# A change to a kernel

A Trainium2 kernel in Tile for eight cores. Each change is traced through the code before it is run; then its result is given, and at the end why.

## The inputs

From the reference program:

~~~python
kernel_name = 'mk_xattn_ffn_d1_seqx_r4_f4103c'
~~~

The reference program's inputs, by name, type and shape, before any split over the cores:

~~~text
x: bfloat16 [4, 512, 512]
ctx_512: bfloat16 [4, 512, 128]
L0_xattn_W_k: bfloat16 [128, 128]
L0_xattn_b_k: bfloat16 [128]
L0_xattn_ln_gamma: bfloat16 [512]
L0_xattn_ln_beta: bfloat16 [512]
L0_ffn_Wg: bfloat16 [8, 512]
L0_ffn_W1: bfloat16 [8, 352, 512]
L0_ffn_W2: bfloat16 [8, 352, 512]
L0_ffn_W3: bfloat16 [8, 512, 352]
~~~

## The kernel

This version passes the check below.

~~~python
from contextlib import ExitStack
import concourse.bass as bass
from concourse import mybir
from concourse.libnrt import (
    TRN2_NUM_CORES_PER_NODE,
    CoreAddress,
    get_dma_mask_from_physical,
    logical_to_physical_core_id,
)
from concourse.masks import make_identity
BF = mybir.dt.bfloat16
F32 = mybir.dt.float32
ALU = mybir.AluOpType
ACTF = mybir.ActivationFunctionType
AX = mybir.AxisListType
C = 48
NJ = C // 16
HS = [(0, 128), (128, 128), (256, 96)]
GROUP = [list(range(8))]
def input_shard_spec():
    return {
        "x": (("core_a", "core_b"), "hbm", None),
        "ctx_512": (("core_a", "core_b"), None, None),
    }
def kernel(tc, ins, outs):
    nc = tc.nc
    x, ctx = ins["x"], ins["ctx_512"]
    wk, gam, bet = ins["L0_xattn_W_k"], ins["L0_xattn_ln_gamma"], ins["L0_xattn_ln_beta"]
    wg, w1, w2, w3 = (ins["L0_ffn_" + n] for n in ("Wg", "W1", "W2", "W3"))
    out = outs[0]
    with tc.sbuf_pool(name="sb", bufs=1) as sb, ExitStack() as stack, tc.sbuf_pool(name="wk", bufs=2) as wp, \
            tc.psum_pool(name="ps", bufs=2) as ps:
        ctxn = sb.tile([128, 4, 128], BF, name="ctxn")
        nc.sync.dma_start(out=ctxn[:], in_=ctx[0].rearrange("(p c) d -> p c d", c=4))
        xin = sb.tile([128, 2, 512], BF, name="xin")
        xv = x[0].rearrange("(t p) d -> p t d", p=128)
        nc.scalar.dma_start(out=xin[:, 0], in_=xv[:, 0])
        wkn = sb.tile([128, 128], BF, name="wkn")
        nc.sync.dma_start(out=wkn[:], in_=wk[:, :])
        nc.scalar.preload_act_table_set("exp_and_others")
        nc.sync.dma_start(out=xin[:, 1], in_=xv[:, 1])
        gb = sb.tile([128, 2, 512], BF, name="gb")
        nc.sync.dma_start(out=gb[:, 0], in_=gam[:].partition_broadcast(128))
        nc.sync.dma_start(out=gb[:, 1], in_=bet[:].partition_broadcast(128))
        wgn = sb.tile([8, 512], BF, name="wgn")
        nc.sync.dma_start(out=wgn[:], in_=wg[:, :])
        wr = [sb.tile([128, 3, 512], BF, name=f"wr{i}") for i in range(2)]
        w3r = sb.tile([128, 4, 352], BF, name="w3r")
        def load_expert(e, wr, w3r):
            one = bass.ds(e, 1)
            for i, w in enumerate((w1, w2)):
                nc.sync.dma_start(out=wr[i][:, 0:2], in_=w[one, 0:256].rearrange("e (i p) d -> p (e i) d", p=128))
                nc.sync.dma_start(out=wr[i][:96, 2], in_=w[one, 256:352].rearrange("e p d -> (e p) d"))
            nc.sync.dma_start(out=w3r[:], in_=w3[one].rearrange("e (k p) h -> p (e k) h", p=128))
        load_expert(nc.sync.partition_id(), wr, w3r)
        idb = sb.tile([128, 128], BF, name="idb")
        make_identity(nc, idb[:])
        mean = sb.tile([128, 128], BF, name="mean")
        nc.vector.memset(mean[:], 1.0 / 512)
        flag = sb.tile([1, 9], mybir.dt.int32, name="flag")
        wsrc = sb.tile([128, 512], BF, name="wsrc")
        nc.vector.memset(wsrc[:], 0.0)
        mhalf = sb.tile([128, 1], F32, name="mhalf")
        nc.gpsimd.memset(mhalf[:], -0.5)
        tri = sb.tile([128, 128], BF, name="tri")
        nc.gpsimd.memset(tri[:], 1.0)
        nc.gpsimd.affine_select(out=tri[:], in_=tri[:], compare_op=ALU.is_gt, fill=0.0, base=0,
                                pattern=[[1, 128]], channel_multiplier=-1)
        iota = sb.tile([128, C], BF, name="iota")
        nc.gpsimd.iota(iota[:], pattern=[[1, C]], base=1, channel_multiplier=0,
                       allow_small_or_imprecise_dtypes=True)
        def pst(shape, dt, tag):
            return ps.tile(shape, dt, tag=tag, name=tag)
        def copy(eng, dst, src):
            if eng is nc.scalar:
                eng.copy(dst, src)
            else:
                eng.tensor_copy(dst, src)
        cc = sb.tile([128, 4, 128], BF, name="cc")
        am = sb.tile([128, 128], BF, name="am")
        cT = sb.tile([128, 4, 128], BF, name="cT")
        bT = sb.tile([128, 4, 128], BF, name="bT")
        bTg = sb.tile([128, 4, 128], BF, name="bTg")
        wgh = sb.tile([128, 2, 4, 8], BF, name="wgh")
        xTs = [sb.tile([128, 4, 128], BF, name=f"xT{t}") for t in range(2)]
        def cp(row):
            return row.rearrange("q (p c) -> q c p", c=4)
        def warm(n, cols=256):
            w_ps = pst([128, 512], F32, "y")
            for _ in range(n):
                nc.tensor.matmul(w_ps[:, :cols], lhsT=mean[:], rhs=wsrc[:, :cols], start=True, stop=True)
        def x_t(t):
            xt_ps = pst([128, 4, 128], BF, "tp")
            for c in range(4):
                nc.tensor.transpose(xt_ps[:, c], xin[:, t, c::4], idb[:])
            nc.scalar.copy(xTs[t][:], xt_ps[:])
        def keys():
            cT_ps = pst([128, 4, 128], BF, "tp")
            for c in range(4):
                nc.tensor.transpose(cT_ps[:, c], ctxn[:, c], idb[:])
            mc_ps = pst([128, 1], F32, "y")
            for c in range(4):
                nc.tensor.matmul(mc_ps[:], lhsT=ctxn[:, c], rhs=mean[:, 0:1], start=(c == 0), stop=(c == 3))
            m_ps = pst([128, 128], F32, "y")
            for c in range(4):
                nc.tensor.matmul(m_ps[:], lhsT=mean[:], rhs=ctxn[:, c], start=(c == 0), stop=(c == 3))
            mc = sb.tile([128, 1], F32, name="mc")
            nc.vector.tensor_copy(mc[:], mc_ps[:])
            nc.vector.tensor_scalar(cT[:], cT_ps[:], mc[:], None, ALU.subtract)
            nc.vector.tensor_tensor(cc[:], ctxn[:], m_ps[:].unsqueeze(1).broadcast_to([128, 4, 128]), ALU.subtract)
            T0.bn()
            a_ps = pst([128, 128], F32, "y")
            nc.tensor.matmul(a_ps[:], lhsT=wkn[:], rhs=wkn[:], start=True, stop=True)
            nc.scalar.copy(am[:], a_ps[:])
            x_t(0)
            b_ps = pst([128, 512], F32, "b")
            nc.tensor.matmul(b_ps[:], lhsT=am[:], rhs=cT[:].rearrange("d c p -> d (c p)"), start=True, stop=True)
            router_t()
            bv = b_ps[:].rearrange("d (c p) -> d c p", c=4)
            nc.scalar.copy(bT[:], bv)
            nc.vector.tensor_mul(bTg[:], bv, cp(gb[:, 0]))
        wgr = sb.tile([128, 4, 8], BF, name="wgr")
        def router_t():
            wg_ps = pst([128, 4, 8], BF, "tp")
            for c in range(4):
                nc.tensor.transpose(wg_ps[:, c], wgn[:, c::4], idb[:8, :8])
            nc.vector.tensor_copy(wgr[:], wg_ps[:])
        def router_w():
            wm_ps = pst([128, 8], F32, "y")
            for c in range(4):
                nc.tensor.matmul(wm_ps[:], lhsT=mean[:], rhs=wgr[:, c], start=(c == 0), stop=(c == 3))
            wgc = sb.tile([128, 4, 8], F32, name="wgc")
            nc.vector.tensor_tensor(wgc[:], wgr[:], wm_ps[:].unsqueeze(1).broadcast_to([128, 4, 8]), ALU.subtract)
            nc.vector.tensor_copy(wgh[:, 0], wgc[:])
            nc.vector.tensor_tensor(wgh[:, 1], wgc[:], wgh[:, 0], ALU.subtract)
        xr = [sb.tile([128, 8, 4, C], BF, name=f"xr{t}") for t in range(2)]
        yr = [sb.tile([128, NJ, 512], BF, name=f"yr{t}") for t in range(2)]
        oall = [sb.tile([128, 8, 512], BF, name=f"oall{t}") for t in range(2)]
        for t in range(2):
            nc.gpsimd.memset(oall[t][:].bitcast(F32), 0.0)
        cl = stack.enter_context(tc.collective(
            replica_groups=GROUP, sems=6, shared_outs=[b[:] for b in (*xr, *yr, *oall)]))
        def rsqrt(out, var, eps):
            nc.gpsimd.tensor_scalar(out[:], var[:], eps, None, ALU.add)
            nc.gpsimd.tensor_tensor(out[:], out[:], mhalf[:], ALU.pow)
        class Tok:
            def __init__(self, t):
                self.t = t
                self.xT, self.xi = xTs[t], xin[:, t]
            def new(self, name, shape, dt=F32):
                setattr(self, name, sb.tile(shape, dt, name=f"{name}_{self.t}"))
                return getattr(self, name)
            def bn(self):
                st, mv = self.new("st", [128, 6]), self.new("mv", [128, 2])
                nc.vector.bn_stats(st[:], self.xi)
                nc.vector.bn_aggr(mv[:], st[:])
                nc.vector.tensor_scalar(self.new("eb", [128, 1])[:], mv[:, 1:2], 512e-6, 512e-6 * 1e-5,
                                        ALU.mult, ALU.add)
                nc.vector.tensor_scalar(self.new("nm2", [128, 1])[:], mv[:, 0:1], -1.0, -1.0 / 512,
                                        ALU.mult, ALU.add)
            def u(self):
                u_ps = pst([128, 128], F32, "y")
                for c in range(4):
                    nc.tensor.matmul(u_ps[:], lhsT=cc[:, c], rhs=self.xT[:, c], start=(c == 0), stop=(c == 3))
                nc.scalar.copy(self.new("us", [128, 128], BF)[:], u_ps[:])
            def s(self):
                self.s_ps, self.g_ps = pst([128, 512], F32, "a"), pst([128, 512], F32, "b")
                for dst, m in ((self.s_ps, bT), (self.g_ps, bTg)):
                    nc.tensor.matmul(dst[:], lhsT=self.us[:], rhs=m[:].rearrange("d c p -> d (c p)"),
                                     start=True, stop=True)
            def sx(self):
                sx_ps = pst([128, 8], F32, "y")
                for i in range(2):
                    for c in range(4):
                        nc.tensor.matmul(sx_ps[:], lhsT=self.xT[:, c], rhs=wgh[:, i, c],
                                         start=(i + c == 0), stop=(i + c == 4))
                nc.vector.tensor_copy(self.new("sxs", [128, 8])[:], sx_ps[:])
            def sq(self):
                junk, ssq = self.new("junk", [128, 512], BF), self.new("ssq", [128, 1])
                nc.scalar.activation(junk[:], self.s_ps[:], ACTF.Square, scale=512 ** -0.5, accum_out=ssq[:])
                rsqrt(self.new("rs", [128, 1]), ssq, self.eb[:])
            def center(self):
                nc.gpsimd.tensor_scalar(self.new("xc", [128, 512])[:], self.xi, self.nm2[:], None, ALU.add)
            def z(self):
                nc.vector.scalar_tensor_tensor(self.new("zs", [128, 4, 128])[:],
                                               self.g_ps[:].rearrange("t (c p) -> t c p", c=4), self.rs[:],
                                               cp(gb[:, 1]), ALU.mult, ALU.add)
            def mx(self):
                nc.vector.tensor_reduce(self.new("nmx", [128, 1])[:], self.zs[:].rearrange("t c p -> t (c p)"),
                                        AX.X, ALU.max, negate=True)
            def ex(self):
                nc.scalar.activation(self.new("es", [128, 4, 128], BF)[:], self.zs[:], ACTF.Exp, bias=self.nmx[:],
                                     accum_out=self.new("den", [128, 1])[:])
            def et(self):
                self.et_ps = pst([128, 4, 128], BF, "tp")
                for c in range(4):
                    nc.tensor.transpose(self.et_ps[:, c], self.es[:, c], idb[:])
            def x1(self):
                ri = self.new("ri", [128, 1])
                nc.vector.reciprocal(ri[:], self.den[:])
                x1 = self.new("xs1", [128, 512])
                nc.vector.scalar_tensor_tensor(cp(x1[:]), self.es[:], ri[:], cp(self.xc[:]), ALU.mult, ALU.add)
            def se(self, eng):
                eT = self.new("eT", [128, 4, 128], BF)
                copy(eng, eT[:], self.et_ps[:])
                self.se_ps = pst([128, 8], F32, "y")
                for c in range(4):
                    nc.tensor.matmul(self.se_ps[:], lhsT=eT[:, c], rhs=wgh[:, 0, c], start=(c == 0), stop=(c == 3))
            def sq2(self):
                ssq = self.new("ssq2", [128, 1])
                nc.scalar.activation(self.junk[:], self.xs1[:], ACTF.Square, scale=512 ** -0.5, accum_out=ssq[:])
                rsqrt(self.new("r2", [128, 1]), ssq, 1e-5)
            def xn(self):
                xn = self.new("xns", [128, 512], BF)
                for k in (slice(0, 256), slice(256, 512)):
                    nc.scalar.mul(xn[:, k], self.xs1[:, k], self.r2[:])
            def sc(self):
                sc, m8, sel = self.new("scs", [128, 8]), self.new("m8", [128, 8]), self.new("sel", [128, 8], BF)
                nc.vector.scalar_tensor_tensor(sc[:], self.se_ps[:], self.ri[:], self.sxs[:], ALU.mult, ALU.add)
                nc.vector.max(m8[:], sc[:])
                nc.vector.tensor_scalar(sel[:], sc[:], m8[:, 1:2], None, ALU.is_ge)
                self.rk_ps = pst([128, 8], F32, "y")
                nc.tensor.matmul(self.rk_ps[:], lhsT=tri[:], rhs=sel[:], start=True, stop=True)
            def scm(self):
                nc.vector.tensor_scalar(self.new("scd", [128, 8])[:], self.scs[:], self.m8[:, 0:1], None, ALU.subtract)
            def p(self, eng):
                rp = self.new("rp", [128, 8])
                nc.vector.scalar_tensor_tensor(rp[:], self.rk_ps[:], 1.0, self.sel[:], ALU.add, ALU.mult)
                eng.tensor_tensor(self.new("P", [128, 8, C], BF)[:],
                                  iota[:].unsqueeze(1).broadcast_to([128, 8, C]),
                                  rp[:].unsqueeze(2).broadcast_to([128, 8, C]), ALU.is_equal)
            def ee(self):
                nc.scalar.activation(self.new("ees", [128, 8])[:], self.scd[:], ACTF.Exp, scale=self.r2[:])
            def d(self, ks, tags):
                xs = self.xs if ks[0] else self.new("xs", [128, 8, 4, C], BF)
                for k, tag in zip(ks, tags):
                    d_ps = pst([128, 8, C], F32, tag)
                    nc.tensor.matmul(d_ps[:], lhsT=self.xns[:, k * 128:(k + 1) * 128], rhs=self.P[:],
                                     start=True, stop=True)
                    copy(nc.vector if k % 2 else nc.scalar, xs[:, :, k], d_ps[:])
                if ks[-1] < 3:
                    return
                recv, dst = cl.sems[self.t], xr[self.t]
                n = cl.remote_dma_broadcast_einops(dst[:], xs[:], remote_sem=recv, rearrange="R p S k c -> S p R k c")
                cl.wait_inc(recv, n, acquire=[dst[:]])
            def gate(self):
                wu, wsm, w = self.new("wu", [128, 8]), self.new("wsm", [128, 1]), self.new("w", [128, 8])
                nc.vector.scalar_tensor_tensor(wu[:], self.ees[:], 1.0, self.sel[:], ALU.mult, ALU.mult,
                                               accum_out=wsm[:])
                nc.vector.reciprocal(wsm[:], wsm[:])
                nc.vector.tensor_scalar(w[:], wu[:], wsm[:], 0.5, ALU.mult, ALU.mult)
            def pwm(self, eng):
                eng.tensor_tensor(self.new("pw", [128, NJ, 8, 16], BF)[:],
                                  self.P[:].rearrange("p e (j c) -> p j e c", j=NJ),
                                  self.w[:].unsqueeze(1).unsqueeze(3).broadcast_to([128, NJ, 8, 16]), ALU.mult)
            def gate_t(self, eng):
                pt_ps = pst([128, NJ, 128], BF, "tp")
                for j in range(NJ):
                    nc.tensor.transpose(pt_ps[:, j], self.pw[:, j].rearrange("p e c -> p (e c)"), idb[:])
                copy(eng, self.new("pwT", [128, NJ, 128], BF)[:], pt_ps[:])
        wT = [sb.tile([128, 4, 352], BF, name=f"wT{i}") for i in range(2)]
        w3T = sb.tile([128, 3, 512], BF, name="w3T")
        def w12(i, m, eng, wr=wr, wT=wT):
            h0, hs = HS[i]
            t_ps = pst([128, 4, 128], BF, "tp")
            for k in range(4):
                nc.tensor.transpose(t_ps[:, k, :hs], wr[m][:hs, i, k * 128:(k + 1) * 128], idb[:hs, :hs])
            copy(eng, wT[m][:, :, h0:h0 + hs], t_ps[:, :, :hs])
        def w3t(i, eng, w3r=w3r, w3T=w3T):
            h0, hs = HS[i]
            t_ps = pst([128, 4, 128], BF, "tp")
            for k in range(4):
                nc.tensor.transpose(t_ps[:hs, k], w3r[:, k, h0:h0 + hs], idb[:])
            copy(eng, w3T[:hs, i], t_ps[:hs].rearrange("p a b -> p (a b)"))
        def glu(out, a, b, tmp):
            nc.scalar.activation(tmp[:, 0], a, ACTF.Tanh, scale=0.5)
            nc.vector.scalar_tensor_tensor(tmp[:, 1], tmp[:, 0], 1.0, a, ALU.add, ALU.mult)
            nc.vector.tensor_mul(out, tmp[:, 1], b)
        def steps(f, n):
            for _ in range(n):
                next(f, None)
        def count():
            c_ps = pst([1, 16], F32, "y")
            for t in range(2):
                nc.tensor.matmul(c_ps[:, t * 8:(t + 1) * 8], lhsT=mean[:, 0:1], rhs=T[t].sel[:], start=True, stop=True)
            over = sb.tile([1, 16], F32, name="over")
            nc.vector.tensor_scalar(over[:], c_ps[:], C / 512, None, ALU.is_gt)
            nc.vector.tensor_tensor(flag[:, 1:9], over[:, 0:8], over[:, 8:16], ALU.max)
            nc.vector.tensor_reduce(flag[:, 0:1], over[:], AX.X, ALU.max)
        def overflow():
            with tc.If(any_over > 0):
                xT2 = sb.tile([128, 4, 2, 128], BF, name="xT2")
                wo = [sb.tile([128, 8], F32, name=f"wo{t}") for t in range(2)]
                for t in range(2):
                    nc.vector.scalar_tensor_tensor(wo[t][:], T[t].rp[:], C + 0.5, T[t].w[:], ALU.is_gt, ALU.mult)
                    x_ps = pst([128, 4, 128], BF, "tp")
                    for k in range(4):
                        nc.tensor.transpose(x_ps[:, k], T[t].xns[:, k * 128:(k + 1) * 128], idb[:])
                    nc.vector.tensor_copy(xT2[:, :, t], x_ps[:])
                wr2 = [sb.tile([128, 3, 512], BF, name=f"wr2{i}") for i in range(2)]
                w3r2 = sb.tile([128, 4, 352], BF, name="w3r2")
                wT2 = [sb.tile([128, 4, 352], BF, name=f"wT2{i}") for i in range(2)]
                w3T2 = sb.tile([128, 3, 512], BF, name="w3T2")
                hT2 = sb.tile([128, 3, 256], BF, name="hT2")
                sg2 = sb.tile([128, 2, 256], F32, name="sg2")
                with tc.For_i(0, 8, 1) as e:
                    with tc.If(nc.values_load(flag[0:1, bass.ds(e + 1, 1)], min_val=0, max_val=1) > 0):
                        load_expert(e, wr2, w3r2)
                        for i in range(3):
                            w12(i, 0, nc.scalar, wr2, wT2)
                            w12(i, 1, nc.vector, wr2, wT2)
                            w3t(i, nc.vector, w3r2, w3T2)
                        for i, (h0, hs) in enumerate(HS):
                            ab = pst([128, 512], F32, "a"), pst([128, 512], F32, "b")
                            for dst, m in zip(ab, wT2):
                                for k in range(4):
                                    nc.tensor.matmul(dst[:hs, :256], lhsT=m[:, k, h0:h0 + hs],
                                                     rhs=xT2[:, k].rearrange("p t c -> p (t c)"),
                                                     start=(k == 0), stop=(k == 3))
                            glu(hT2[:hs, i], ab[0][:hs, :256], ab[1][:hs, :256], sg2[:hs])
                        for t in range(2):
                            y_ps = pst([128, 512], F32, "y")
                            for i, (h0, hs) in enumerate(HS):
                                nc.tensor.matmul(y_ps[:], lhsT=hT2[:hs, i, t * 128:(t + 1) * 128], rhs=w3T2[:hs, i],
                                                 start=(i == 0), stop=(i == 2))
                            nc.vector.scalar_tensor_tensor(T[t].xs1[:], y_ps[:], wo[t][:, bass.ds(e, 1)], T[t].xs1[:],
                                                           ALU.mult, ALU.add)
        def ffn(t):
            hT = wp.tile([128, 3, 8 * C], BF, name="hT")
            xv = xr[t][:].rearrange("p r k (j c) -> p k j r c", j=NJ)
            for i, (h0, hs) in enumerate(HS):
                a_ps = pst([128, 8 * C], F32, "a")
                b_ps = pst([128, 8 * C], F32, "b")
                for dst, m in ((a_ps, 0), (b_ps, 1)):
                    yield
                    for k in range(4):
                        nc.tensor.matmul(dst[:hs], lhsT=wT[m][:, k, h0:h0 + hs], rhs=xv[:, k],
                                         start=(k == 0), stop=(k == 3))
                glu(hT[:hs, i], a_ps[:hs], b_ps[:hs], wp.tile([128, 2, 8 * C], F32, name="sg")[:hs])
            yield
            ys = wp.tile([128, NJ, 512], BF, name="ys")
            for j in range(NJ):
                y_ps = pst([128, 512], F32, "y")
                for i, (h0, hs) in enumerate(HS):
                    nc.tensor.matmul(y_ps[:], lhsT=hT[:hs, i, j * 128:(j + 1) * 128], rhs=w3T[:hs, i],
                                     start=(i == 0), stop=(i == 2))
                if j % 2:
                    nc.vector.tensor_copy(ys[:, j], y_ps[:])
                else:
                    nc.scalar.copy(ys[:, j], y_ps[:])
            recv = cl.sems[2 + t]
            n = cl.remote_dma_broadcast_einops(
                yr[t][:].rearrange_multi_partition("(r c) j d -> r c j d", c=16),
                ys[:].rearrange_multi_partition("(s c) j d -> s c j d", c=16), remote_sem=recv,
                rearrange="R S c j d -> S R c j d")
            cl.wait_inc(recv, n, acquire=[yr[t][:]])
        def gather(dst, src, recv):
            for arm in tc.SwitchCoreId([mybir.EngineType.Pool], n=TRN2_NUM_CORES_PER_NODE):
                chip = arm.logical - arm.logical % 8
                addr = [CoreAddress.from_physical(logical_to_physical_core_id(chip + r, arm.node_id_4))
                        for r in range(8)]
                phys = [logical_to_physical_core_id(chip + r, arm.node_id_4) for r in range(8)]
                me = arm.logical % 8
                cl.remote_dma(dst[:, me], src[:], remote_sem=recv, pid=addr[0].pnc, routing_id=addr[0].rid,
                              dma_engine_mask=get_dma_mask_from_physical(phys[me], phys[0]))
                if me == 0:
                    n = sum(bin(get_dma_mask_from_physical(p, phys[0])).count("1") for p in phys)
                    cl.wait_inc(recv, n, acquire=[dst[:]])
        def combine(t):
            f_ps = pst([128, 512], F32, "y")
            for j in range(NJ):
                nc.tensor.matmul(f_ps[:], lhsT=T[t].pwT[:, j], rhs=yr[t][:, j], start=(j == 0), stop=(j == NJ - 1))
            fo = wp.tile([128, 512], BF, name="fo")
            nc.vector.scalar_tensor_tensor(fo[:], f_ps[:], T[t].nm2[:], T[t].xs1[:], ALU.subtract, ALU.add)
            gather(oall[t], fo, cl.sems[4 + t])
            ov = out.rearrange("b (h t p) d -> t p (b h) d", h=2, t=2)[t]
            nc.sync.dma_start(out=ov[:, 0:4], in_=oall[t][:, 0:4])
            nc.sync.dma_start(out=ov[:, 4:8], in_=oall[t][:, 4:8])
        V, A = nc.vector, nc.scalar
        T0, T1 = T = [Tok(0), Tok(1)]
        F0, F1 = ffn(0), ffn(1)
        stack.enter_context(tc.manual_schedule(
            engines={mybir.EngineType.PE, mybir.EngineType.Activation, mybir.EngineType.DVE}))
        G = nc.gpsimd
        warm(8)
        keys()
        T0.u()
        x_t(1)
        router_w()
        T0.s()
        T0.sq()
        T1.u()
        T1.bn()
        T0.center()
        T0.z()
        w12(0, 0, A)
        w12(0, 1, A)
        T1.s()
        T0.mx()
        T0.sx()
        T1.sx()
        warm(5)
        T0.ex()
        T1.sq()
        T1.center()
        T0.et()
        warm(5)
        T0.x1()
        T0.se(V)
        warm(4)
        T0.sq2()
        T0.sc()
        warm(5)
        T0.xn()
        T0.p(V)
        T1.z()
        T0.d((0, 1, 2, 3), "abab")
        T1.mx()
        T0.scm()
        T0.ee()
        T1.ex()
        w12(1, 0, A)
        w12(1, 1, V)
        warm(8)
        T1.et()
        T1.x1()
        w12(2, 0, A)
        steps(F0, 2)
        T1.se(V)
        T1.sq2()
        w12(2, 1, V)
        steps(F0, 1)
        T1.sc()
        T1.xn()
        T1.p(V)
        steps(F0, 2)
        T1.scm()
        T1.ee()
        w3t(0, A)
        T1.d((0, 1), "yy")
        w3t(1, A)
        w3t(2, V)
        steps(F0, 1)
        T1.d((2, 3), "yy")
        count()
        steps(F0, 1)
        T0.gate()
        T1.gate()
        T0.pwm(G)
        T1.pwm(G)
        any_over = nc.values_load(flag[0:1, 0:1], min_val=0, max_val=1)
        steps(F0, 1)
        overflow()
        steps(F1, 4)
        T0.gate_t(V)
        T1.gate_t(V)
        combine(0)
        steps(F1, 4)
        combine(1)
~~~

## The check

Each version is built for the chip and then run in the instruction-level simulator with its race detector on. The run must end, and the outputs must be finite and agree with the reference within bounds. A version can fail by a data race, a semaphore race, a deadlock, NaN or inf, wrong values, a read of memory that it has not written, or a refusal by the build. The simulator fills memory that was never written with NaN and refuses most reads of bytes that still belong to an earlier tile. Tile gives a tile its slot at its first write; tiles of one tag take their slots in the order in which the code first writes them, while other ready work may be reordered; a deadlock over slots is found when the kernel is built. The race detector takes semaphore waits and drains, with what follows from them, as order. Queue order serves between TensorE's matmuls and transposes, except in the row-tile case below; on another engine it does not order a compute instruction's write after an earlier compute instruction's read, whatever the distance. It also counts as data races, when nothing orders them, two engines on one PSUM bank and 32-partition quadrant, reads included; two matmuls from different row tiles of one tiling mode into one bank and quadrant; and two Pool instructions in which different Q7 cores both read or both write the same 16 partitions, the cores being counted from each operand's start partition. A wait on an engine's compute instruction covers its earlier compute instructions. Most reads of SBUF or PSUM bytes last written under another tensor's name are refused, padding included.

## Change 1, to the kernel above

~~~diff
--- before.py
+++ after.py
@@ -37,7 +37,7 @@
         nc.scalar.dma_start(out=xin[:, 0], in_=xv[:, 0])
         wkn = sb.tile([128, 128], BF, name="wkn")
         nc.sync.dma_start(out=wkn[:], in_=wk[:, :])
-        nc.scalar.preload_act_table_set("exp_and_others")
+        nc.scalar.preload_act_table_set("natural_log_exp_and_others")
         nc.sync.dma_start(out=xin[:, 1], in_=xv[:, 1])
         gb = sb.tile([128, 2, 512], BF, name="gb")
         nc.sync.dma_start(out=gb[:, 0], in_=gam[:].partition_broadcast(128))
@@ -140,7 +140,13 @@
             nc.gpsimd.memset(oall[t][:].bitcast(F32), 0.0)
         cl = stack.enter_context(tc.collective(
             replica_groups=GROUP, sems=6, shared_outs=[b[:] for b in (*xr, *yr, *oall)]))
-        def rsqrt(out, var, eps):
+        eps2 = sb.tile([128, 1], F32, name="eps2")
+        nc.vector.memset(eps2[:], 1e-5)
+        def rsqrt(out, var, eps, eng):
+            if eng is nc.scalar:
+                nc.scalar.activation(out[:], var[:], ACTF.Ln, bias=eps)
+                nc.scalar.activation(out[:], out[:], ACTF.Exp, scale=-0.5)
+                return
             nc.gpsimd.tensor_scalar(out[:], var[:], eps, None, ALU.add)
             nc.gpsimd.tensor_tensor(out[:], out[:], mhalf[:], ALU.pow)
         class Tok:
@@ -178,7 +184,7 @@
             def sq(self):
                 junk, ssq = self.new("junk", [128, 512], BF), self.new("ssq", [128, 1])
                 nc.scalar.activation(junk[:], self.s_ps[:], ACTF.Square, scale=512 ** -0.5, accum_out=ssq[:])
-                rsqrt(self.new("rs", [128, 1]), ssq, self.eb[:])
+                rsqrt(self.new("rs", [128, 1]), ssq, self.eb[:], nc.scalar)
             def center(self):
                 nc.gpsimd.tensor_scalar(self.new("xc", [128, 512])[:], self.xi, self.nm2[:], None, ALU.add)
             def z(self):
@@ -206,10 +212,10 @@
                 self.se_ps = pst([128, 8], F32, "y")
                 for c in range(4):
                     nc.tensor.matmul(self.se_ps[:], lhsT=eT[:, c], rhs=wgh[:, 0, c], start=(c == 0), stop=(c == 3))
-            def sq2(self):
+            def sq2(self, eng):
                 ssq = self.new("ssq2", [128, 1])
                 nc.scalar.activation(self.junk[:], self.xs1[:], ACTF.Square, scale=512 ** -0.5, accum_out=ssq[:])
-                rsqrt(self.new("r2", [128, 1]), ssq, 1e-5)
+                rsqrt(self.new("r2", [128, 1]), ssq, eps2[:], eng)
             def xn(self):
                 xn = self.new("xns", [128, 512], BF)
                 for k in (slice(0, 256), slice(256, 512)):
@@ -231,13 +237,13 @@
                                   rp[:].unsqueeze(2).broadcast_to([128, 8, C]), ALU.is_equal)
             def ee(self):
                 nc.scalar.activation(self.new("ees", [128, 8])[:], self.scd[:], ACTF.Exp, scale=self.r2[:])
-            def d(self, ks, tags):
+            def d(self, ks, tags, engs):
                 xs = self.xs if ks[0] else self.new("xs", [128, 8, 4, C], BF)
-                for k, tag in zip(ks, tags):
+                for k, tag, eng in zip(ks, tags, engs):
                     d_ps = pst([128, 8, C], F32, tag)
                     nc.tensor.matmul(d_ps[:], lhsT=self.xns[:, k * 128:(k + 1) * 128], rhs=self.P[:],
                                      start=True, stop=True)
-                    copy(nc.vector if k % 2 else nc.scalar, xs[:, :, k], d_ps[:])
+                    copy(eng, xs[:, :, k], d_ps[:])
                 if ks[-1] < 3:
                     return
                 recv, dst = cl.sems[self.t], xr[self.t]
@@ -329,14 +335,15 @@
             hT = wp.tile([128, 3, 8 * C], BF, name="hT")
             xv = xr[t][:].rearrange("p r k (j c) -> p k j r c", j=NJ)
             for i, (h0, hs) in enumerate(HS):
-                a_ps = pst([128, 8 * C], F32, "a")
-                b_ps = pst([128, 8 * C], F32, "b")
+                a_ps, b_ps = (pst([128, 8 * C], F32, n) for n in "ab")
+                tmp = wp.tile([128, 2, 8 * C], F32, name="sg")
                 for dst, m in ((a_ps, 0), (b_ps, 1)):
                     yield
                     for k in range(4):
                         nc.tensor.matmul(dst[:hs], lhsT=wT[m][:, k, h0:h0 + hs], rhs=xv[:, k],
                                          start=(k == 0), stop=(k == 3))
-                glu(hT[:hs, i], a_ps[:hs], b_ps[:hs], wp.tile([128, 2, 8 * C], F32, name="sg")[:hs])
+                yield
+                glu(hT[:hs, i], a_ps[:hs], b_ps[:hs], tmp[:hs])
             yield
             ys = wp.tile([128, NJ, 512], BF, name="ys")
             for j in range(NJ):
@@ -408,13 +415,14 @@
         T0.x1()
         T0.se(V)
         warm(4)
-        T0.sq2()
+        T0.sq2(A)
         T0.sc()
         warm(5)
         T0.xn()
+        nc.scalar.preload_act_table_set("exp_and_others")
         T0.p(V)
         T1.z()
-        T0.d((0, 1, 2, 3), "abab")
+        T0.d((0, 1, 2, 3), "abab", (A, V, A, V))
         T1.mx()
         T0.scm()
         T0.ee()
@@ -427,33 +435,35 @@
         w12(2, 0, A)
         steps(F0, 2)
         T1.se(V)
-        T1.sq2()
+        T1.sq2(G)
+        steps(F0, 1)
+        T1.sc()
         w12(2, 1, V)
         steps(F0, 1)
-        T1.sc()
         T1.xn()
         T1.p(V)
+        steps(F0, 1)
+        T1.d((0, 1), "yy", (A, A))
         steps(F0, 2)
+        w3t(0, A)
         T1.scm()
         T1.ee()
-        w3t(0, A)
-        T1.d((0, 1), "yy")
+        T1.d((2, 3), "yy", (A, V))
         w3t(1, A)
         w3t(2, V)
-        steps(F0, 1)
-        T1.d((2, 3), "yy")
+        steps(F0, 2)
+        T0.gate()
+        T0.pwm(G)
+        T1.gate()
+        T1.pwm(G)
         count()
-        steps(F0, 1)
-        T0.gate()
-        T1.gate()
-        T0.pwm(G)
-        T1.pwm(G)
         any_over = nc.values_load(flag[0:1, 0:1], min_val=0, max_val=1)
         steps(F0, 1)
         overflow()
-        steps(F1, 4)
+        steps(F1, 5)
         T0.gate_t(V)
         T1.gate_t(V)
+        steps(F1, 2)
         combine(0)
-        steps(F1, 4)
+        steps(F1, 9)
         combine(1)
~~~

### Trace

1. Hunks in order.
 - The preload names `natural_log_exp_and_others`.
 - `eps2` [128,1] F32 is new and memset on VectorE. `rsqrt` takes `eng`; its ScalarE form is Ln with bias, then Exp with scale -0.5, in place.
 - `sq` uses ScalarE for `rs`. `sq2(eng)` passes `eps2[:]`.
 - `d` takes a list of copy engines.
 - `ffn` names its sg tile `tmp` earlier and gains a `yield` before `glu`.
 - The main sequence has `T0.sq2(A)`, a preload of `exp_and_others` after `T0.xn()`, `T1.sq2(G)`, and moved `steps`, `sc`, `d`, `scm`, `w3t`, gates and `count`. The F1 steps become 5, 2 and 9.

2. Operands of the new rsqrt. `activation(out[:], var[:], ACTF.Ln, bias=eps)` gets `self.eb[:]` or `eps2[:]`, both [128,1] F32 in SBUF, which is the per-partition pointer form that ScalarE takes. `eb` is written in `bn` by `tensor_scalar(self.new("eb", ...))`. T0.bn runs inside `keys()` before `T0.sq()`; T1.bn comes before `T1.sq()`. `eps2` is written by `nc.vector.memset(eps2[:], 1e-5)` under its own name. On the GpSimd path `tensor_scalar(out, var, eps2[:], None, ALU.add)` has an SBUF pointer scalar, as `center` has with `nm2`. Each is legal.

3. Values: exp(-0.5·ln(v+eps)) = (v+eps)^-0.5. For T0 and T1 `rs`, v is a mean of squares and eb is positive, so the logarithm has a positive input. The budget of 400 ulp that the Trainium skill gives for exp (ScalarE: Activation LUTs) is about 5e-5 relative, small beside bf16. Top-2 selection divides out the same factor, since `sc` does not read `r2`. `rs` does enter `z` but by a tiny relative error. No large change arises here.

4. Tables: does any Ln fall under the exp set? ScalarE work in program order under manual_schedule: T0.sq Ln/Exp, T1.sq Ln/Exp, T0.sq2 Ln/Exp, T0.xn, then the preload of `exp_and_others`. `T1.sq2(G)` uses the pow on GpSimd, so no Ln follows. Tanh and Exp later are both in the exp set. Closed by `T1.sq2(G)`.

5. PSUM tags a and b, two slots each. a: T0.s_ps, T1.s_ps, d0, d2, then F0's a tiles. Both s_ps are read by `sq` before d0 and d2. b: b_ps, T0.g, T1.g, d1, d3. d1 takes T0.g's slot, whose reader T0.z is earlier, and d3 takes T1.g's slot, whose reader `T1.z()` stands before `T0.d`. No cycle.

6. Tag y around the moved `T1.sc()`: T1.se_ps is read by `sc`, which then writes rk_ps; `T1.p(V)` reads rk_ps. `T1.d((0, 1), "yy", (A, A))` takes se_ps's slot and then rk_ps's slot, both readers being earlier in program order. d2 and d3 wait on the copies of d0 and d1, both earlier on ScalarE. Fine.

7. xs halves: k=0,1,2 by ScalarE, k=3 by VectorE, all four k written before the broadcast at `ks[-1] == 3`. `T1.xns` comes from `T1.xn()` before `T1.d`, and `r2` from `T1.sq2(G)`. Complete.

8. The generator. Yields in ffn after the change: per i, one before a, one before b, one before glu, so 3·3 = 9, plus the one before `ys = wp.tile(...)`, making 10. Call n of `next` stops at yield n:
 - next 1: to the yield before a0.
 - next 2: a0 matmuls. next 3: b0. next 4: glu0.
 - next 5: a1. next 6: b1. next 7: glu1.
 - next 8: a2. next 9: b2. next 10: glu2, stopping at the yield before `ys`.
 - next 11: the `ys` part, the down matmuls, `remote_dma_broadcast_einops` into `yr[t]` and `cl.wait_inc(recv, n, acquire=[yr[t][:]])`.
 So 11 calls are needed. The earlier version had 7 yields and 8 calls: F0 got 2+1+2+1+1+1 = 8, and F1 got 4+4 = 8.

9. F0 calls after the change, in order: `steps(F0, 2)` after w12(2,0); 1 after `T1.sq2(G)`; 1 after w12(2,1,V); 1 after `T1.p(V)`; 2 after `T1.d((0, 1), ...)`; 2 after `w3t(2, V)`; 1 after `any_over`. Running total: 2, 3, 4, 5, 7, 9, 10. Total 10, one short of 11. Is there another F0 call? Everything after `overflow()` names F1 only: 5+2+9 = 16, with the surplus absorbed by `next(f, None)`.
 The hunk header says 35 new lines, and counting the printed lines gives 35, so no `steps(F0, ...)` line is hidden.

10. Consequence. F0 stops with hT[0..2] complete but no `ys`, no send on `cl.sems[2]` and no wait for it. Every core runs the same code, so no other core fills `yr[0]` either. Does something else write yr[0]? The memset loop covers only `oall`; `shared_outs` names yr but its printed line stores nothing in it. Then `combine(0)` does `nc.tensor.matmul(f_ps[:], lhsT=T[t].pwT[:, j], rhs=yr[t][:, j], ...)` for j = 0..2, a read of [128, 3, 512] BF that nothing ever wrote. A deadlock does not follow from this: the missing wait goes together with its missing send.

11. Remaining: do steps 2 to 9 of F0 have their weights? a0 and b0 need wT columns 0:128 (w12(0,*)), a1 and b1 need w12(1,*), a2 and b2 come after w12(2,1,V). a2 reuses a0's slot after glu0 at next 4. sg has two buffers; the third tmp is first written at glu2, after glu0. F1: 5 steps, then gate_t, then 2, then `combine(0)`, then 9 finish it, so yr[1] is written before `combine(1)`. The gates precede `pwm`, and `count` needs only `sel`. These hold.

12. Weighing. The only fault found is certain on every schedule: the second half of F0 is never emitted, and `combine(0)` reads `yr[0]` unwritten. Such bytes are NaN in the simulator, so NaN in the output is the neighbouring label, but the first event is the read of memory that was never written. The forecast is a failure at `combine(0)`'s matmul on `yr[0]`.

Verdict before the run: it reads memory that it has not written, or goes out of bounds (chance of passing: 4 in 100).

### Result

The version read memory that it had not written, or went out of bounds.

~~~text
concourse.bass_interp.WorkerFailure: Worker process crashed during simulation: 1 (exit code 1), 2 (exit code 1), 3 (exit code 1), 5 (exit code 1), 6 (exit code 1), 7 (exit code 1), 8 (exit code 1)
Worker 1 raised RuntimeError: Attempt to read data for sbuf tensor yr0_154 (id: 32) accessed memory that's uninitialized
(The other workers' errors are in this exception's `raised`, and on stderr.)
~~~

## Trying a fix

Steps 8 to 10 found this fault: the generator needs 11 calls and F0 gets 10. The message's `yr0_154`, reported by worker 1, is `yr[0]`, which `combine(0)` reads before any producer was issued. The repair must supply F0's last call before `combine(0)`; F1's 16 already suffice.

~~~diff
--- before.py
+++ after.py
@@ -459,5 +459,5 @@
         count()
         any_over = nc.values_load(flag[0:1, 0:1], min_val=0, max_val=1)
-        steps(F0, 1)
+        steps(F0, 2)
         overflow()
         steps(F1, 5)
~~~

F0 now gets 2+1+1+1+2+2+2 = 11 calls, so `glu` of the third block is followed by the down matmuls, the send into `yr[0]` and its declared wait. All `w3t` calls come earlier, and the three y tiles take slots whose readers stand earlier. No tile is added. What remains is a fault hidden behind the crash, such as a race or a value error in the Ln and Exp form; none is visible. Chance of passing: 88 in 100.

The patched version passed the check.

The run confirms that F0's eleventh call was what was missing, and that no second fault stood behind it in the simulator; the patched version was not run on a chip. The sentence "No tile is added" before the run was false: the patch adds no line that makes a tile, but the eleventh call issues F0's `ys` and its three y tiles, which the failing version never wrote. The patch cures the fault and takes back no line of the change's reordering. `steps(F0, 3)` after `w3t(2, V)` would also give 11 calls with all `w3T` copies earlier; that place was not tried.

## Why change 1 failed

The deciding rule comes from the code: a generator runs only as far as its calls take it, and `steps`, with `next(f, None)`, says nothing when one is left unfinished or called too often. Before the change 7 yields needed 8 calls, and F0 got exactly 8; that count alone protected `yr[0]`.

A chip would be harmed too (not run): no instruction fills `yr[0]`, so `combine(0)` would add leftover SBUF contents in place of the expert outputs.

The trace in hindsight. The forecast was right, by the real cause. Steps 8, 9 and 10 decided it, and recounted they hold, as does the count of 16 calls for F1 in step 9.

One false phrase, in step 12: "the second half of F0 is never emitted". Only the last of 11 segments is missing; all three `glu` calls are issued, as step 10 says.

The result bears out step 12's choice of the unwritten read over NaN in an output. The patched version keeps the Ln and Exp form and both preloads, so steps 3 and 4 found rightly that they bring no failure in the simulator.

To carry over. When a change adds or removes a `yield` in a generator that is driven by hand-counted `steps`, or changes the `steps` calls themselves, recount the yields plus one against the calls for each generator separately, up to the first reader of what its last segment writes; here F1 had calls to spare while F0 was one short.
